# Transformer forward pass: attention, two expert layers, linear attention, final norm

A Trainium2 kernel in raw Bass, and a series of changes to it. Each change is traced through the code, then its result is given.

The kernel keeps the token blocks in `x` and `delta` in SBUF and runs its stages as blocks of per-engine instruction streams, ordered by explicit semaphores. In `attention` a preamble block transposes and folds the weights and normalises block 0. The main block then pipelines units of attention with a lead of three heads: TensorE forms scores, transposes and mixes, ScalarE takes exponentials, VectorE takes maxima and reciprocals, and Pool scales the probabilities and takes the inverse standard deviation. Many matmul operands are split into a high and a low part, and `product` sums three of the cross products in PSUM. Nearly all of the printed waits inside the `Fori` loops use `at(it, per, n)` so that counts grow with the iteration, and `Chain` counts the vector queue's own steps on `dve_step`.

## The inputs

The reference program's inputs, by name, type and shape:

~~~text
L0_attn_x: float32 [16, 256, 128]
L0_attn_w_qkv: float32 [128, 3072]
L0_attn_w_out: float32 [1024, 128]
L0_attn_b_out: float32 [128]
L0_ffn_sw1: float32 [128, 256]
L0_ffn_sw2: float32 [128, 256]
L0_ffn_sw3: float32 [256, 128]
L0_ffn_ew1: float32 [8, 128, 256]
L0_ffn_ew2: float32 [8, 128, 256]
L0_ffn_ew3: float32 [8, 256, 128]
L0_ffn_rw: float32 [128, 8]
L0_ffn_rb: float32 [8]
L1_attn_Wq: float32 [128, 128]
L1_attn_Wk: float32 [128, 128]
L1_attn_Wv: float32 [128, 128]
L1_attn_Wo: float32 [128, 128]
L1_attn_gw: float32 [1, 8]
L1_attn_sw: float32 [1, 8]
L1_ffn_gate_w: float32 [16, 128]
L1_ffn_gate_b: float32 [16]
L1_ffn_We1: float32 [16, 128, 64]
L1_ffn_be1: float32 [16, 64]
L1_ffn_We2: float32 [16, 64, 128]
L1_ffn_be2: float32 [16, 128]
L1_ffn_We3: float32 [16, 128, 64]
L1_ffn_be3: float32 [16, 64]
L1_ffn_ws1: float32 [128, 128]
L1_ffn_bs1: float32 [128]
L1_ffn_ws2: float32 [128, 128]
L1_ffn_bs2: float32 [128]
L1_ffn_ws3: float32 [128, 128]
L1_ffn_bs3: float32 [128]
~~~

## The kernel

This version passes the check below. Parts that the changes do not touch are left out, as marked.

~~~python
import numpy as np
import concourse.bass as bass
from concourse import mybir
from contextlib import ExitStack
F32 = mybir.dt.float32
F32R = mybir.dt.float32r
I32 = mybir.dt.int32
U32 = mybir.dt.uint32
ALU = mybir.AluOpType
ACT = mybir.ActivationFunctionType
AX = mybir.AxisListType.X
P = 128
TILES = 4
W = TILES * P
EPS = 1e-5
def at(it, per, n):
    return it * per + n
def as32(ap):
    return ap.bitcast(F32)
def product(pe, out, w, x, start=True, stop=True):
    (wh, wl), (xh, xl) = w, x
    pe.matmul(out, wh, xh, start=start, stop=False)
    pe.matmul(out, wh, xl, start=False, stop=False)
    return pe.matmul(out, wl, xh, start=False, stop=stop)
def wait_apart(eng, sem, n, passed):
    eng.wait_ge(sem, n).then_inc(passed, 1)
class Chain:
    def __init__(self, eng, sem, passed, per):
        self.passed = passed
        self.eng, self.sem, self.per, self.it, self.n, self.base = eng, sem, per, 0, 0, 0
    def begin(self, it):
        self.base, self.it, self.n = self.n, it, 0
    def link(self, ins, apart=False):
        ins.then_inc(self.sem, 1)
        self.n += 1
        n = at(self.it, self.per, self.base + self.n)
        if apart:
            wait_apart(self.eng, self.sem, n, self.passed)
        else:
            self.eng.wait_ge(self.sem, n)
    def step(self, ins):
        ins.then_inc(self.sem, 1)
        self.n += 1
    def end(self):
        assert self.n == self.per, (self.n, self.per)
def row_stats(ch, tiles, stats, mean_var, var_eps, ready):
    dve = ch.eng
    for t in range(TILES):
        ins = dve.bn_stats(stats[:, t, :], tiles(t))
        if t < TILES - 1:
            ch.step(ins)
    ch.link(ins, apart=True)
    for t in range(TILES):
        ins = dve.bn_aggr(mean_var[:, t, :], stats[:, t, :])
        if t < TILES - 1:
            ch.step(ins)
    ch.link(ins)
    dve.tensor_scalar(var_eps[:, :], mean_var[:, :, 1], EPS, None, ALU.add).then_inc(ready, 1)
def inverse_std(pool, var_eps, minus_half, rstd, ready, n_ready, done):
    pool.wait_ge(ready, n_ready)
    pool.tensor_tensor(rstd[:, :], var_eps[:, :], minus_half[:, 0:TILES], ALU.pow).then_inc(done, 1)
def normalised(dve, tiles_out, tiles_in, mean_var, rstd):
    for t in range(TILES):
        ins = dve.tensor_scalar(tiles_out(t), tiles_in(t), mean_var[:, t, 0:1], rstd[:, t:t + 1],
                                ALU.subtract, ALU.mult)
    return ins
class Norms:
    def __init__(self, sb, sem, tag):
        self.stats = sb(f"{tag}_stats", [P, TILES, 6], F32)
        self.mean_var = sb(f"{tag}_mean_var", [P, TILES, 2], F32)
        self.var_eps = sb(f"{tag}_var_eps", [P, TILES], F32)
        self.rstd = sb(f"{tag}_rstd", [P, TILES], F32)
        self.branch = sb(f"{tag}_branch", [P, W], F32)
        self.y = sb(f"{tag}_y", [P, W], F32)
        self.var_ready = sem(f"{tag}_var_ready")
# ... lines 76 to 79 left out
        self.yT_lo_ready = sem(f"{tag}_yT_lo_ready")
    def y_tile(self, t):
        return self.y[:, t * P:(t + 1) * P]
def add_branch(ch, nb, x_blk, delta_blk, it, n):
    dve = ch.eng
    row_stats(ch, lambda t: delta_blk[:, t * P:(t + 1) * P], nb.stats, nb.mean_var, nb.var_eps, nb.var_ready)
    def finish():
        dve.wait_ge(nb.rstd_ready, at(it, 4, 2 * n + 1))
        ch.link(normalised(dve, lambda t: nb.branch[:, t * P:(t + 1) * P],
                           lambda t: delta_blk[:, t * P:(t + 1) * P], nb.mean_var, nb.rstd))
        ch.link(dve.tensor_tensor(x_blk, x_blk, nb.branch[:, :], ALU.add), apart=True)
    return finish
def build(nc, a, out):
    x_in, w_qkv, w_out = a["L0_attn_x"], a["L0_attn_w_qkv"], a["L0_attn_w_out"]
    B, N, D = x_in.shape
    NT = B * N // P
    NBLK = NT // TILES
    INNER = w_out.shape[0]
    HEADS = 16
    DH = INNER // HEADS
# ... lines 100 to 102 left out
    ITS = NBLK // 2
    with ExitStack() as ctx:
        def sb(name, shape, dt):
            return ctx.enter_context(nc.sbuf_tensor(name, shape, dt))
        def sem(name):
            return ctx.enter_context(nc.semaphore(name))
# ... lines 109 to 113 left out
        bank = [ctx.enter_context(nc.psum_tensor(f"bank{i}", [P, W], F32)) for i in range(8)]
# ... lines 115 to 139 left out
def attention(nc, a, g):
    x, delta, ident, bank = g["x"], g["delta"], g["ident"], g["bank"]
    minus_half, b_out = g["minus_half"], g["b_out"]
    B, N, NBLK, INNER, HEADS, DH, ITS = (g[k] for k in ("B", "N", "NBLK", "INNER", "HEADS", "DH", "ITS"))
    x_loaded, attn_w_loaded, later_w_loaded = g["x_loaded"], g["attn_w_loaded"], g["later_w_loaded"]
    E0, HID, E1, INTER = g["E0"], g["HID"], g["E1"], g["INTER"]
    PAIRS = HEADS // 2
    SCALE = float(DH) ** -0.5
    ctx = ExitStack()
    with ctx:
        def sb(name, shape, dt):
            return ctx.enter_context(nc.sbuf_tensor(name, shape, dt))
        def sem(name):
            return ctx.enter_context(nc.semaphore(name))
# ... lines 154 to 161 left out
        c = [[sb(f"c_{k}{p}", [P, W], F32R) for k in ("hi", "lo")] for p in range(2)]
        outT = g["outT"]
        neg_max = sb("neg_max", [P, 2, 2], F32)
        row_sum = sb("row_sum", [P, 2, 2], F32)
        inv_sum = sb("inv_sum", [P, 2, 2], F32)
        z_bank, s_bank, t_bank, c_bank, o_bank, m_bank = bank[0], bank[1:3], bank[3:5], bank[5], bank[6], bank[7]
        z_done, z_hi_done, z_lo_done = sem("z_done"), sem("z_hi_done"), sem("z_lo_done")
        s_done, max_done, exp_done = sem("s_done"), sem("max_done"), sem("exp_done")
        inv_done, probs_ready = sem("inv_done"), sem("probs_ready")
        t_done, t_hi_done, t_lo_done = sem("t_done"), sem("t_hi_done"), sem("t_lo_done")
        c_done, c_hi_done, c_lo_done = sem("c_done"), sem("c_hi_done"), sem("c_lo_done")
        o_done, outT_done, back_done, delta_done = sem("o_done"), sem("outT_done"), sem("back_done"), sem("delta_done")
        y_lo_done, y_hi_done = sem("y_lo_done"), sem("y_hi_done")
        dve_step, passed = sem("dve_step"), sem("passed")
        UN = 2 * HEADS
        U2, H2 = 2 * UN, 2 * HEADS
        LEAD = 3
        def xt(it, n):
            return lambda t: x[:, it * 2 + n, t * P:(t + 1) * P]
        later = []
        xr = a["L0_attn_x"].rearrange("b n d -> (b n) d").rearrange("(m t p) d -> m p t d", p=P, t=TILES)
        dve_chain = Chain(nc.vector, dve_step, passed, 2 * 9)
        def stats_of(it, n):
            row_stats(dve_chain, xt(it, n), nb.stats, nb.mean_var, nb.var_eps, nb.var_ready)
        def make_y(it, n):
            dve = nc.vector
            dve.wait_ge(nb.rstd_ready, at(it, 2, n + 1))
            if n:
                dve.wait_ge(nb.y_transposed, at(it, 2, n))
                dve.wait_ge(y_lo_done, at(it, 2, n))
                dve.wait_ge(c_done, at(it, U2, UN * (n - 1) + 2))
            normalised(dve, nb.y_tile, xt(it, n), nb.mean_var, nb.rstd).then_inc(nb.y_ready, 1)
            dve.wait_ge(nb.y_ready, at(it, 2, n + 1))
            dve_chain.link(dve.tensor_copy(y_tok[n % 2][0][:, :], nb.y[:, :]))
            dve.sem_inc(y_hi_done, 1)
        def y_lo(it, n):
            nc.gpsimd.wait_ge(y_hi_done, at(it, 2, n + 1))
            nc.gpsimd.tensor_tensor(y_tok[n % 2][1][:, :], nb.y[:, :], as32(y_tok[n % 2][0][:, :]), ALU.subtract)\
                .then_inc(y_lo_done, 1)
        with ExitStack() as pctx:
            def psb(name, shape, dt):
                return pctx.enter_context(nc.sbuf_tensor(name, shape, dt))
            def psem(name):
                return pctx.enter_context(nc.semaphore(name))
            wqkv_sb = psb("wqkv_sb", [P, 3 * INNER], F32)
            wout_sb = psb("wout_sb", [P, PAIRS, P], F32)
            wT = psb("wT", [P, 3, PAIRS, P], F32)
# ... lines 209 to 219 left out
            with nc.Block() as block:
                @block.sync
                def _(sp):
                    sp.dma_start(x[:, 0, :].rearrange("p (t d) -> p t d", t=TILES), xr[0]).then_inc(x_loaded, 16)
                    sp.dma_start(wqkv_sb[:, :], a["L0_attn_w_qkv"]).then_inc(attn_w_loaded, 16)
                    sp.dma_start(wout_sb[:, :, :],
                                 a["L0_attn_w_out"].rearrange("(c p) n -> p c n", p=P)).then_inc(attn_w_loaded, 16)
                    with nc.allow_non_contiguous_dma(reason="a bias column"):
                        sp.dma_start(b_out[:, :], a["L0_attn_b_out"].rearrange("(p o) -> p o", o=1))\
                            .then_inc(attn_w_loaded, 16)
                @block.gpsimd
                def _(pool):
                    pool.memset(ident[:, :], 0.0).then_inc(ident_ready, 1)
                    pool.wait_ge(ident_ready, 1)
                    pool.affine_select(out=ident[:, :], in_=ident[:, :], compare_op=ALU.not_equal, fill=1.0,
                                       base=0, pattern=[[-1, P]], channel_multiplier=1).then_inc(ident_ready, 1)
                    pool.memset(g["be2"][:, :], 0.0).then_inc(ident_ready, 1)
                    pool.memset(minus_half[:, :], -0.5).then_inc(ident_ready, 1)
                    pool.memset(x[:, NBLK:, :], 0.0)
                    pool.memset(delta[:, NBLK + 1:, :], 0.0)
                    pool.memset(g["outT"][:, :], 0.0)
                    pool.wait_ge(ident_ready, 4)
                    inverse_std(pool, nb.var_eps, minus_half, nb.rstd, nb.var_ready, 1, nb.rstd_ready)
                    y_lo(0, 0)
                @block.tensor
                def _(pe):
                    pe.wait_ge(ident_ready, 2)
                    pe.wait_ge(attn_w_loaded, 48)
                    for j in range(3 * PAIRS):
                        ins = pe.transpose(bank[j // 4][:, j % 4 * P:(j % 4 + 1) * P], wqkv_sb[:, j * P:(j + 1) * P],
                                           ident[:, :])
                        if j % 4 == 3:
                            ins.then_inc(w_transposed, 1)
                    pe.wait_ge(w_copied, 3 * PAIRS // 4)
                    for j in range(2 * HEADS):
                        h = head_of(j % HEADS)
                        r = slice(DH * (h % 2), DH * (h % 2) + DH)
                        lhs, rhs = (wT[r, 0, h // 2, :], wT[r, 1, h // 2, :]) if j < HEADS else \
                            (wT[r, 2, h // 2, :], wout_sb[r, h // 2, :])
                        ins = pe.matmul(bank[j // 4][:, j % 4 * P:(j % 4 + 1) * P], lhs, rhs, start=True, stop=True)
                        if j % 4 == 3:
                            ins.then_inc(folded, 1)
                @block.scalar
                def _(act):
                    for j in range(3 * PAIRS // 4):
                        act.wait_ge(w_transposed, j + 1)
                        act.activation(wT[:, :, :, :].rearrange("p a c d -> p (a c d)")[:, j * W:(j + 1) * W],
                                       bank[j][:, :], ACT.Copy).then_inc(w_copied, 1)
                    for j in range(HEADS // 2):
                        act.wait_ge(folded, j + 1)
                        act.activation(bank_of(j, 0), bank[j][:, :].rearrange("p (h d) -> p h d", d=P), ACT.Copy,
                                       scale=SCALE if j < HEADS // 4 else 1.0).then_inc(fold_hi, 1)
                @block.vector
                def _(dve):
                    dve.wait_ge(x_loaded, 16)
                    stats_of(0, 0)
                    make_y(0, 0)
                    for j in range(HEADS // 2):
                        dve.wait_ge(fold_hi, j + 1)
                        dve.scalar_tensor_tensor(out=bank_of(j, 1), in0=bank[j][:, :].rearrange("p (h d) -> p h d", d=P),
                                                 scalar=SCALE if j < HEADS // 4 else 1.0, in1=as32(bank_of(j, 0)), op0=ALU.mult, op1=ALU.subtract).then_inc(fold_lo, 1)
        block = ctx.enter_context(nc.Block())
        @block.sync
        def _(sp):
            for m in range(1, NBLK):
                sp.dma_start(x[:, m, :].rearrange("p (t d) -> p t d", t=TILES), xr[m]).then_inc(x_loaded, 16)
            def column(v):
                return v.rearrange("(p o) -> p o", o=1)
            def load(dst, src):
# ... lines 289 to 327 left out
        def _(pe):
            def transpose_y(it, n):
                pe.wait_ge(nb.y_ready, at(it, 2, n + 1))
                if n:
                    pe.wait_ge(delta_done, at(it, 2, n))
                for t in range(TILES):
                    ins = pe.transpose(m_bank[:, t * P:(t + 1) * P], nb.y_tile(t), ident[:, :])
                ins.then_inc(nb.y_transposed, 1)
            def project(it, h):
                if h % HEADS == 0:
# ... lines 338 to 344 left out
            def scores(it, u):
# ... lines 346 to 349 left out
                if u >= 2:
                    pe.wait_ge(exp_done, at(it, U2, u - 1))
                keys = [k[:, b * N:(b + 1) * N] for k in yT[h // HEADS % 2]]
                for q in range(2):
# ... lines 354 to 356 left out
            def transpose_probs(it, u):
                pe.wait_ge(probs_ready, at(it, U2, u + 1))
                pe.wait_ge(t_hi_done, at(it, U2, u + 1))
                pe.wait_ge(t_lo_done, at(it, U2, u + 1))
                for q in range(2):
                    for k in range(2):
# ... lines 363 to 365 left out
            def mix(it, u):
                h, b = u // 2, u % 2
                pe.wait_ge(t_hi_done, at(it, U2, u + 3))
                pe.wait_ge(t_lo_done, at(it, U2, u + 3))
                if b == 0:
                    pe.wait_ge(c_hi_done, at(it, H2, h + 1))
                    pe.wait_ge(c_lo_done, at(it, H2, h + 1))
                for k in range(2):
                    s = slice((2 * b + k) * P, (2 * b + k + 1) * P)
                    ins = product(pe, c_bank[:, b * N:(b + 1) * N], [v[:, s] for v in y_tok[h // HEADS % 2]],
                                  [v[:, k * N:(k + 1) * N] for v in pT[u % 2]], start=(k == 0), stop=(k == 1))
                ins.then_inc(c_done, 1)
            def project_out(it, h):
                pe.wait_ge(c_hi_done, at(it, H2, h + 2))
# ... lines 380 to 384 left out
            def slot(it, h):
                project(it, h + 3)
                if h >= -1:
                    mix(it, 2 * h + 2)
                if h >= 0:
                    project_out(it, h)
                if h >= -2:
                    transpose_probs(it, 2 * h + 4)
                scores(it, 2 * h + 6)
                if h >= -1:
                    mix(it, 2 * h + 3)
                scores(it, 2 * h + 7)
                if h >= -2:
                    transpose_probs(it, 2 * h + 5)
# ... lines 399 to 417 left out
        def _(act):
            def yT_hi(it, n):
                act.wait_ge(nb.y_transposed, at(it, 2, n + 1))
                if n:
                    act.wait_ge(c_done, at(it, U2, UN * (n - 1) + 2))
                act.activation(yT[n % 2][0][:, :], m_bank[:, :], ACT.Copy).then_inc(nb.yT_hi_ready, 1)
            def z_hi(it, h):
                act.wait_ge(z_done, at(it, H2, h + 1))
                if h >= 2:
                    act.wait_ge(s_done, at(it, U2, 2 * h - 2))
                act.activation(z[h % 2][0][:, :], z_bank[:, :], ACT.Copy).then_inc(z_hi_done, 1)
            def exps(it, u):
                act.wait_ge(max_done, at(it, U2, u + 1))
                if u >= 2:
                    act.wait_ge(t_done, at(it, U2, u - 1))
                for q in range(2):
                    ins = act.activation(probs[u % 2][:, q * N:(q + 1) * N], s_bank[u % 2][:, q * N:(q + 1) * N],
                                         ACT.Exp, bias=neg_max[:, u % 2, q:q + 1],
                                         accum_out=row_sum[:, u % 2, q:q + 1])
                ins.then_inc(exp_done, 1)
            def pT_hi(it, u):
                act.wait_ge(t_done, at(it, U2, u + 1))
                act.wait_ge(c_done, at(it, U2, u + 1))
                act.activation(pT[u % 2][0][:, :], t_bank[u % 2][:, :], ACT.Copy).then_inc(t_hi_done, 1)
            def c_hi(it, h):
                act.wait_ge(c_done, at(it, U2, 2 * h + 4))
                act.wait_ge(o_done, at(it, H2, h + 1))
                act.activation(c[h % 2][0][:, :], c_bank[:, :], ACT.Copy).then_inc(c_hi_done, 1)
            act.sem_inc(t_hi_done, 2)
            act.sem_inc(c_hi_done, 1)
            act.sem_inc(outT_done, 1)
            def slot(it, h):
                z_hi(it, h + 3)
                if h >= -2:
                    exps(it, 2 * h + 5)
                    pT_hi(it, 2 * h + 4)
                if h >= -1:
                    c_hi(it, h + 1)
                exps(it, 2 * h + 6)
                if h >= -2:
                    pT_hi(it, 2 * h + 5)
            yT_hi(0, 0)
            for h in range(-LEAD, 0):
                slot(0, h)
            with act.Fori(0, ITS) as it:
                for p in range(2):
                    for j in range(HEADS):
                        slot(it, HEADS * p + j)
                        if j == 8:
                            yT_hi(it, p + 1)
                    act.wait_ge(o_done, at(it, H2, HEADS * (p + 1) + 2))
                    act.wait_ge(back_done, at(it, 2, p + 1))
                    act.activation(outT[:, :], o_bank[:, :], ACT.Identity, bias=b_out[:, 0:1]).then_inc(outT_done, 1)
        @block.gpsimd
        def _(pool):
            def norm_probs(it, u):
                wait_apart(pool, inv_done, at(it, U2, u + 1), passed)
                for q in range(2):
                    v = probs[u % 2][:, q * N:(q + 1) * N]
                    ins = pool.tensor_scalar(v, v, inv_sum[:, u % 2, q:q + 1], 1.0, ALU.mult, ALU.mult)
                ins.then_inc(probs_ready, 1)
            pool.sem_inc(c_done, 2)
            pool.sem_inc(o_done, 2)
            for u in range(2 * LEAD - 1):
                norm_probs(0, u)
            with pool.Fori(0, ITS) as it:
                for p in range(2):
                    for s in range(UN):
                        norm_probs(it, UN * p + s + 2 * LEAD - 1)
                        if s == 8:
                            inverse_std(pool, nb.var_eps, minus_half, nb.rstd, nb.var_ready, at(it, 2, p + 2),
                                        nb.rstd_ready)
                        if s == 13:
                            y_lo(it, p + 1)
        @block.vector
        def _(dve):
            ch = dve_chain
            def yT_lo(it, n):
                dve.wait_ge(nb.yT_hi_ready, at(it, 2, n + 1))
                dve.tensor_tensor(yT[n % 2][1][:, :], m_bank[:, :], as32(yT[n % 2][0][:, :]), ALU.subtract)\
                    .then_inc(nb.yT_lo_ready, 1)
            def z_lo(it, h):
                dve.wait_ge(z_hi_done, at(it, H2, h + 1))
                dve.tensor_tensor(z[h % 2][1][:, :], z_bank[:, :], as32(z[h % 2][0][:, :]), ALU.subtract)\
                    .then_inc(z_lo_done, 1)
            def maxima(it, u):
                dve.wait_ge(s_done, at(it, U2, u + 1))
                dve.tensor_reduce(neg_max[:, u % 2, :], s_bank[u % 2][:, :].rearrange("p (q k) -> p q k", q=2),
                                  AX, ALU.max, negate=True).then_inc(max_done, 1)
            def inverse_sums(it, u):
                dve.wait_ge(exp_done, at(it, U2, u + 1))
                dve.reciprocal(inv_sum[:, u % 2, :], row_sum[:, u % 2, :]).then_inc(inv_done, 1)
            def pT_lo(it, u):
                dve.wait_ge(t_hi_done, at(it, U2, u + 3))
                dve.tensor_tensor(pT[u % 2][1][:, :], t_bank[u % 2][:, :], as32(pT[u % 2][0][:, :]), ALU.subtract)\
                    .then_inc(t_lo_done, 1)
            def c_lo(it, h):
                dve.wait_ge(c_hi_done, at(it, H2, h + 2))
                dve.tensor_tensor(c[h % 2][1][:, :], c_bank[:, :], as32(c[h % 2][0][:, :]), ALU.subtract)\
                    .then_inc(c_lo_done, 1)
            dve.sem_inc(t_lo_done, 2)
            dve.sem_inc(c_lo_done, 1)
            yT_lo(0, 0)
            def slot(it, h):
                z_lo(it, h + 3)
                if h >= -1:
                    pT_lo(it, 2 * h + 3)
                if h >= -2:
                    inverse_sums(it, 2 * h + 5)
                maxima(it, 2 * h + 6)
                if h >= -2:
                    pT_lo(it, 2 * h + 4)
                if h >= -1:
                    c_lo(it, h + 1)
                inverse_sums(it, 2 * h + 6)
                maxima(it, 2 * h + 7)
            def store(it, n):
                wait_apart(dve, back_done, at(it, 2, n + 1), passed)
                dve.tensor_copy(delta[:, it * 2 + n, :], m_bank[:, :]).then_inc(delta_done, 1)
            for h in range(-LEAD, 0):
                slot(0, h)
            with dve.Fori(0, ITS) as it:
                ch.begin(it)
                for p in range(2):
                    for j in range(HEADS):
                        slot(it, HEADS * p + j)
                        if j == 1:
                            store(it, p)
                        if j == 3:
                            dve.wait_ge(x_loaded, 16 * NBLK)
                            stats_of(it, p + 1)
                        if j == 6:
                            make_y(it, p + 1)
                        if j == 8:
                            yT_lo(it, p + 1)
                ch.end()
            store(ITS, 0)
def split_weights(act, dve, pairs, hi_done, staged):
    for n, (raw, hi, lo) in enumerate(pairs):
        if act is not None:
            act.activation(hi, raw, ACT.Copy).then_inc(hi_done, 1)
        else:
            dve.wait_ge(hi_done, n + 1)
            dve.tensor_tensor(lo, raw, as32(hi), ALU.subtract).then_inc(staged, 1)
def experts(nc, a, g, layer):
    x, delta, ident, bank, minus_half = g["x"], g["delta"], g["ident"], g["bank"], g["minus_half"]
    NBLK, ITS = g["NBLK"], g["ITS"]
    E = g["E1"] if layer else g["E0"]
    LO = 32
    HALVES = 1 if layer else g["HID"] // P
    STEPS = E // 2 + 1 if layer else (E + 1) * HALVES
    SHARED = HALVES
    MAPS = (STEPS - SHARED) // HALVES
# ... lines 571 to 574 left out
    NLATER = 16 * g["n_later"]
    ctx = ExitStack()
    with ctx:
        def sb(name, shape, dt):
            return ctx.enter_context(nc.sbuf_tensor(f"{tag}_{name}", shape, dt))
        def sem(name):
            return ctx.enter_context(nc.semaphore(f"{tag}_{name}"))
# ... lines 582 to 595 left out
        with ExitStack() as pctx:
            made = pctx.enter_context(nc.semaphore(f"{tag}_made"))
            hi_done = pctx.enter_context(nc.semaphore(f"{tag}_hi_done"))
            lo_done = pctx.enter_context(nc.semaphore(f"{tag}_split"))
            gate_transposed = pctx.enter_context(nc.semaphore(f"{tag}_gate_transposed"))
            gate_copied = pctx.enter_context(nc.semaphore(f"{tag}_gate_copied"))
            small = pctx.enter_context(nc.semaphore(f"{tag}_small"))
# ... lines 603 to 613 left out
                def _(pool):
                    pool.memset(pick32[:, :, :], 0.0).then_inc(made, 1)
                    pool.iota(count[:, :], pattern=[[1, E]], base=0, channel_multiplier=0).then_inc(made, 1)
                    pool.memset(exp_base[:, :], float(np.e))
                    pool.memset(gate[:, :, :], 0.0)
                    if layer:
                        v = pick32[:, :, :].rearrange("e m (h i) -> e m h i", h=2)
                        pattern = [[2, MAPS], [1, 2], [0, P // 2]]
                    else:
                        v, pattern = pick32[:, :, :], [[1, MAPS], [0, P]]
                    for n, row in enumerate((0, LO)):
                        pool.wait_ge(made, 2 + n)
                        pool.affine_select(out=v, in_=v, compare_op=ALU.not_equal, fill=1.0, base=row,
                                           pattern=pattern, channel_multiplier=-1).then_inc(made, 1)
                    if layer:
                        pool.memset(before[:, :, :], 0.0).then_inc(made, 1)
                        pool.memset(after[:, :, :], 0.0).then_inc(made, 1)
                        pool.wait_ge(made, 6)
                        for t, sign in ((before, 1), (after, -1)):
                            v = t[:, :, :].rearrange("p t (i j) -> p t i j", j=4)
                            pool.affine_select(out=v, in_=v, compare_op=ALU.is_ge, fill=1.0, base=0,
                                               pattern=[[0, TILES], [-sign, 4], [sign, 4]],
                                               channel_multiplier=0).then_inc(made, 1)
                @block.tensor
                def _(pe):
                    pe.wait_ge(later_loaded(g), NLATER)
                    if layer:
                        pe.transpose(bank[0][:, 0:E], g["raw1_gate"][:, :], ident[0:E, 0:E]).then_inc(gate_transposed, 1)
                @block.scalar
                def _(act):
                    act.wait_ge(later_loaded(g), NLATER)
                    if layer:
                        act.wait_ge(gate_transposed, 1)
                        act.activation(gateT32[:, :], bank[0][:, 0:E], ACT.Copy).then_inc(gate_copied, 1)
                        act.wait_ge(gate_copied, 1)
                    split_weights(act, None, pairs, hi_done, lo_done)
                @block.vector
                def _(dve):
                    dve.wait_ge(later_loaded(g), NLATER)
                    dve.wait_ge(made, 4)
                    dve.tensor_copy(pick[:, :, :], pick32[:, :, :])
                    for t in range(TILES):
                        dve.tensor_copy(place[:, t, :], count[:, :])
                    split_weights(None, dve, pairs, hi_done, lo_done)
# ... lines 658 to 675 left out
        gate_bank = (bank[4], bank[7])
        a_done, b_done, silu_done, prod_done = sem("a_done"), sem("b_done"), sem("silu_done"), sem("prod_done")
        map_done, h_done, h_hi_done, h_lo_done = sem("map_done"), sem("h_done"), sem("h_hi_done"), sem("h_lo_done")
        down_done, outT_done, back_done, delta_done = sem("down_done"), sem("outT_done"), sem("back_done"), sem("delta_done")
        logit_done = sem("logit_done")
        gate_ready, gT_done, gT_hi_ready, gT_lo_ready = sem("gate_ready"), sem("gT_done"), sem("gT_hi_ready"), sem("gT_lo_ready")
        branch_ready, x_added = sem("branch_ready"), sem("x_added")
        diff_ready, exp_ready = sem("diff_ready"), sem("exp_ready")
        dve_step, passed = sem("dve_step"), sem("passed")
        S2, M2 = 2 * STEPS, 2 * MAPS
        (T_STATS1, T_RSTD1, T_BRANCH, T_ADD, T_STATS2, T_RSTD2, T_Y, T_YT, T_ROUTE, T_GATE, T_EXP, T_GT, AHEAD) = \
            (2, 2, 3, 4, 6, 7, 8, 0, 1, 1, 2, 6, 2) if layer else (0, 2, 3, 3, 4, 4, 5, 6, 7, 7, 10, 14, 1)
        T_OUT = 3 if layer else 2
        PARTS = 5
        block = ctx.enter_context(nc.Block())
        def gated(k):
            return k % STEPS >= SHARED
        def map_of(k):
            return k // STEPS * MAPS + (k % STEPS - SHARED) // HALVES
        def last_of(m):
            return m // MAPS * STEPS + SHARED + (m % MAPS + 1) * HALVES - 1
        logit_read = diff_ready
        @block.tensor
        def _(pe):
            def transpose_y(it, n):
                pe.wait_ge(nb.y_ready, at(it, 2, n + 1))
                if n and T_YT < T_OUT:
                    pe.wait_ge(gT_lo_ready, at(it, 2, n))
                elif n:
                    pe.wait_ge(delta_done, at(it, 2, n))
                for t in range(TILES):
                    ins = pe.transpose(m_bank[:, t * P:(t + 1) * P], nb.y_tile(t), ident[:, :])
                ins.then_inc(nb.y_transposed, 1)
            def route(it, n):
                pe.wait_ge(nb.yT_hi_ready, at(it, 2, n + 1))
# ... lines 711 to 734 left out
            def gate_map(it, k):
# ... lines 736 to 742 left out
                w = pick[:, (k % STEPS - SHARED) // HALVES, :]
                pe.matmul(gate_bank[map_of(k) % 2][:, :], w, gT[n % 2][:, :], start=True, stop=True).then_inc(map_done, 1)
            def down(it, k):
                s = k % STEPS
# ... lines 747 to 788 left out
        def _(act):
            def yT_hi(it, n):
                act.wait_ge(nb.y_transposed, at(it, 2, n + 1))
                if n:
                    act.wait_ge(down_done, at(it, S2, STEPS * (n - 1) + 1))
# ... lines 794 to 813 left out
            def store(it, n):
                act.wait_ge(back_done, at(it, 2, n + 1))
                act.activation(delta[:, it * 2 + n, :], m_bank[:, :], ACT.Copy).then_inc(delta_done, 1)
# ... lines 817 to 850 left out
        def _(pool):
            def h_lo(it, k):
                pool.wait_ge(h_hi_done, at(it, S2, k + 1))
                pool.tensor_tensor(h_w[k % 3][1][:, :], h[k % 3][:, :], as32(h_w[k % 3][0][:, :]), ALU.subtract)\
                    .then_inc(h_lo_done, 1)
            def rstd(it, n, second):
                inverse_std(pool, nb.var_eps, minus_half, nb.rstd, nb.var_ready, at(it, 4, 2 * n + 1 + second),
                            nb.rstd_ready)
            def add(it, n):
                pool.wait_ge(branch_ready, at(it, 2, n + 1))
                pool.tensor_tensor(x[:, it * 2 + n, :], x[:, it * 2 + n, :], nb.branch[:, :], ALU.add)\
# ... lines 862 to 887 left out
        def _(dve):
            ch = Chain(dve, dve_step, passed, 86 if layer else 58)
            def norm1(it, n):
                if n:
                    dve.wait_ge(nb.y_ready, at(it, 2, n))
                row_stats(ch, lambda t: delta[:, it * 2 + n + 1, t * P:(t + 1) * P], nb.stats, nb.mean_var,
                          nb.var_eps, nb.var_ready)
            def branch(it, n):
                dve.wait_ge(nb.rstd_ready, at(it, 4, 2 * n + 1))
                normalised(dve, lambda t: nb.branch[:, t * P:(t + 1) * P],
                           lambda t: delta[:, it * 2 + n + 1, t * P:(t + 1) * P], nb.mean_var, nb.rstd)\
                    .then_inc(branch_ready, 1)
            def make_y(it, n):
                dve.wait_ge(nb.rstd_ready, at(it, 4, 2 * n + 2))
                if n:
                    dve.wait_ge(nb.y_transposed, at(it, 2, n))
                normalised(dve, nb.y_tile, lambda t: x[:, it * 2 + n, t * P:(t + 1) * P], nb.mean_var, nb.rstd)\
                    .then_inc(nb.y_ready, 1)
            def norm2(it, n):
                wait_apart(dve, x_added, at(it, 2, n + 1), passed)
                row_stats(ch, lambda t: x[:, it * 2 + n, t * P:(t + 1) * P], nb.stats, nb.mean_var, nb.var_eps,
                          nb.var_ready)
            def yT_lo(it, n):
                dve.wait_ge(nb.yT_hi_ready, at(it, 2, n + 1))
                dve.tensor_tensor(yT[n % 2][1][:, :], m_bank[:, :], as32(yT[n % 2][0][:, :]), ALU.subtract)\
                    .then_inc(nb.yT_lo_ready, 1)
# ... lines 914 to 918 left out
            def top_two(values):
# ... lines 920 to 926 left out
                for i, count in enumerate((ch.step, ch.link)):
                    count(dve.tensor_tensor(hit[i][:, :, :], place[:, :, :],
                                            top_place[:, :, i:i + 1].to_broadcast([P, TILES, E]), ALU.is_equal))
            def routing0(it, n, part):
                if part == 0:
                    dve.wait_ge(logit_done, at(it, 2, n + 1))
# ... lines 933 to 941 left out
                if part == 4:
# ... lines 943 to 951 left out
                    ins.then_inc(gate_ready, 1)
            def routing1(it, n, part):
                if part == 0:
                    dve.wait_ge(logit_done, at(it, 2, n + 1))
# ... lines 956 to 1053 left out
def later_loaded(g):
    return g["later_w_loaded"]
def linear_attention(nc, a, g):
    x, delta, ident, bank, minus_half, raw = g["x"], g["delta"], g["ident"], g["bank"], g["minus_half"], g["raw_lin"]
    NBLK, ITS = g["NBLK"], g["ITS"]
    H, d = 16, 8
    KVN = H * d * d
    QKV = 3 * P
    PROJ = QKV + 2 * H
    NLATER = 16 * g["n_later"]
    ctx = ExitStack()
    with ctx:
        def sb(name, shape, dt):
            return ctx.enter_context(nc.sbuf_tensor(f"lin_{name}", shape, dt))
        def sem(name):
            return ctx.enter_context(nc.semaphore(f"lin_{name}"))
# ... lines 1070 to 1079 left out
        with nc.Block() as block:
            @block.gpsimd
            def _(pool):
                pool.memset(tri[:, :], 1.0).then_inc(made, 1)
                pool.memset(own[:, :], 1.0).then_inc(made, 1)
                pool.memset(ones[:, :], 1.0)
                pool.memset(o[1][:, :, :], 0.0)
                pool.wait_ge(made, 2)
                pool.affine_select(out=tri[:, :], in_=tri[:, :], compare_op=ALU.is_ge, fill=0.0, base=0,
                                   pattern=[[1, P]], channel_multiplier=-1)
                pool.affine_select(out=own[:, :], in_=own[:, :], compare_op=ALU.is_ge, fill=0.0, base=0,
                                   pattern=[[-d, H]], channel_multiplier=1).then_inc(made, 1)
                pool.wait_ge(made, 3)
                pool.affine_select(out=own[:, :], in_=own[:, :], compare_op=ALU.is_ge, fill=0.0, base=d - 1,
                                   pattern=[[d, H]], channel_multiplier=-1).then_inc(made, 1)
            @block.tensor
            def _(pe):
                for i in range(4):
                    ins = pe.transpose(bank[0][:, i * P:(i + 1) * P], raw[:, i, :], ident[:, :])
                ins.then_inc(folded, 1)
                pe.wait_ge(gated, 2)
                pe.matmul(bank[1][:, 0:H], raw[:, 1, :], sw_own[:, :], start=True, stop=True).then_inc(folded, 1)
            @block.vector
            def _(dve):
                dve.wait_ge(made, 4)
                dve.tensor_scalar(sw_own[:, :], own[:, :], g["sw"][:, 0:1], None, ALU.mult).then_inc(gated, 1)
                dve.tensor_scalar(proj32[:, QKV + H:], own[:, :], g["gw"][:, 0:1], None, ALU.mult).then_inc(gated, 1)
                dve.wait_ge(hi_done, 1)
                dve.tensor_tensor(proj_w[1][:, :], proj32[:, :], as32(proj_w[0][:, :]), ALU.subtract)
            @block.scalar
            def _(act):
                act.wait_ge(folded, 1)
                act.activation(proj32[:, 0:QKV], bank[0][:, 0:QKV], ACT.Copy).then_inc(copied, 1)
                act.activation(woT[:, :], bank[0][:, QKV:], ACT.Copy)
                act.wait_ge(folded, 2)
                act.activation(proj32[:, QKV:QKV + H], bank[1][:, 0:H], ACT.Copy).then_inc(copied, 1)
                act.wait_ge(copied, 2)
                act.wait_ge(gated, 2)
                act.activation(proj_w[0][:, :], proj32[:, :], ACT.Copy).then_inc(hi_done, 1)
# ... lines 1119 to 1146 left out
        def _(pe):
            def transpose_y(it, n):
                pe.wait_ge(nb.y_ready, at(it, 2, n + 1))
                if n:
                    pe.wait_ge(proj_read, at(it, T2, TILES * n))
                for t in range(TILES):
                    ins = pe.transpose(m_bank[:, t * P:(t + 1) * P], nb.y_tile(t), ident[:, :])
                ins.then_inc(nb.y_transposed, 1)
            def project(it, j):
                n, t = j // TILES, j % TILES
# ... lines 1157 to 1165 left out
            def cumulate(it, n):
# ... lines 1167 to 1172 left out
                pe.matmul(sum_bank[:, 0:TILES * H], tri[:, :], v, start=True, stop=False)
                pe.matmul(second, ones[:, :], first, start=False, stop=True).then_inc(sum_done, 1)
            def states(it, j):
                t = j % TILES
# ... lines 1177 to 1223 left out
        def _(act):
            def yT_hi(it, n):
                act.wait_ge(nb.y_transposed, at(it, 2, n + 1))
                if n:
                    act.wait_ge(proj_done, at(it, T2, TILES * n))
# ... lines 1229 to 1270 left out
        def _(pool):
            def rstd(it, n, second):
                inverse_std(pool, nb.var_eps, minus_half, nb.rstd, nb.var_ready, at(it, 4, 2 * n + 1 + second),
                            nb.rstd_ready)
            def outer(it, j):
                n, t = j // TILES, j % TILES
                pool.wait_ge(kw_ready, at(it, 2, n + 1))
                pool.wait_ge(s_done, at(it, T2, j + (1 if t % 2 else 2)))
                out = kv[:, t, :].rearrange("p (h k e) -> p h k e", k=d, e=d)
                k = kw[n % 2][:, t, :].rearrange("p (h k o) -> p h k o", k=d, o=1).to_broadcast([P, H, d, d])
# ... lines 1281 to 1314 left out
            def make_y(it, n):
                dve.wait_ge(nb.rstd_ready, at(it, 4, 2 * n + 2))
                if n:
                    dve.wait_ge(nb.y_transposed, at(it, 2, n))
                normalised(dve, nb.y_tile, lambda t: x[:, it * 2 + n, t * P:(t + 1) * P], nb.mean_var, nb.rstd)\
                    .then_inc(nb.y_ready, 1)
            def yT_lo(it, n):
                dve.wait_ge(nb.yT_hi_ready, at(it, 2, n + 1))
                dve.tensor_tensor(yT[1][:, :], m_bank[:, :], as32(yT[0][:, :]), ALU.subtract)\
                    .then_inc(nb.yT_lo_ready, 1)
# ... lines 1325 to 1391 left out
def finish(nc, g, out):
    x, delta, minus_half = g["x"], g["delta"], g["minus_half"]
    NBLK = g["NBLK"]
    with ExitStack() as ctx:
        def sb(name, shape, dt):
            return ctx.enter_context(nc.sbuf_tensor(f"fin_{name}", shape, dt))
        def sem(name):
            return ctx.enter_context(nc.semaphore(f"fin_{name}"))
# ... lines 1400 to 1409 left out
            def _(dve):
                ch = Chain(dve, dve_step, passed, 0)
                for m in range(NBLK):
                    row_stats(ch, lambda t: delta[:, m + 1, t * P:(t + 1) * P], stats[:, m], mean_var[:, m],
                              var_eps[:, m], var_ready)
                for m in range(NBLK):
                    dve.wait_ge(rstd_ready, m + 1)
                    ch.link(normalised(dve, lambda t: branch[m % 2][:, t * P:(t + 1) * P],
                                       lambda t: delta[:, m + 1, t * P:(t + 1) * P], mean_var[:, m], rstd[:, m]))
                    dve.tensor_tensor(x[:, m, :], x[:, m, :], branch[m % 2][:, :], ALU.add).then_inc(x_ready, 1)
            @block.gpsimd
            def _(pool):
                for m in range(NBLK):
                    inverse_std(pool, var_eps[:, m], minus_half, rstd[:, m], var_ready, m + 1, rstd_ready)
            @block.sync
            def _(sp):
                for m in range(NBLK):
                    sp.wait_ge(x_ready, m + 1)
                    sp.dma_start(o[m], x[:, m, :].rearrange("p (t d) -> p t d", t=TILES)).then_inc(out_stored, 16)
                sp.wait_ge(out_stored, 16 * NBLK)
_INS = ["L0_attn_x", "L0_attn_w_qkv", "L0_attn_w_out", "L0_attn_b_out", "L0_ffn_sw1", "L0_ffn_sw2", "L0_ffn_sw3",
# ... lines 1431 to 1434 left out
def kernel(**inputs):
# ... lines 1436 to 1441 left out
    for name in _INS:
        arr = _np.ascontiguousarray(inputs[name])
        arrays[f"in_{name}_dram"] = arr
        args[name] = nc.dram_tensor(f"in_{name}_dram", arr.shape, _mybir.dt.from_np(arr.dtype),
                                    kind="ExternalInput").ap()
    shape = inputs["L0_attn_x"].shape
    out = nc.dram_tensor("out_0_dram", shape, _mybir.dt.float32, kind="ExternalOutput").ap()
# ... lines 1449 to 1452 left out
~~~

## The check

Each version is built for the chip and then run in the instruction-level simulator with its race detector on. The run must end, and the outputs must be finite and agree with the reference within bounds. A version can fail by a data race (a PSUM bank conflict among them), a semaphore race, a deadlock, NaN or inf, wrong values, a read of memory that it has not written, or a refusal by the build. The simulator fills memory that was never written with NaN and refuses most reads of bytes that still belong to an earlier tile.

## Change 1, to the kernel above

~~~diff
--- before.py
+++ after.py
@@ -59,8 +59,8 @@
 def inverse_std(pool, var_eps, minus_half, rstd, ready, n_ready, done):
     pool.wait_ge(ready, n_ready)
     pool.tensor_tensor(rstd[:, :], var_eps[:, :], minus_half[:, 0:TILES], ALU.pow).then_inc(done, 1)
-def normalised(dve, tiles_out, tiles_in, mean_var, rstd):
-    for t in range(TILES):
+def normalised(dve, tiles_out, tiles_in, mean_var, rstd, tiles=range(TILES)):
+    for t in tiles:
         ins = dve.tensor_scalar(tiles_out(t), tiles_in(t), mean_var[:, t, 0:1], rstd[:, t:t + 1],
                                 ALU.subtract, ALU.mult)
     return ins
@@ -171,7 +171,7 @@
         t_done, t_hi_done, t_lo_done = sem("t_done"), sem("t_hi_done"), sem("t_lo_done")
         c_done, c_hi_done, c_lo_done = sem("c_done"), sem("c_hi_done"), sem("c_lo_done")
         o_done, outT_done, back_done, delta_done = sem("o_done"), sem("outT_done"), sem("back_done"), sem("delta_done")
-        y_lo_done, y_hi_done = sem("y_lo_done"), sem("y_hi_done")
+        half_y_ready, y_lo_done, y_hi_done = sem("half_y_ready"), sem("y_lo_done"), sem("y_hi_done")
         dve_step, passed = sem("dve_step"), sem("passed")
         UN = 2 * HEADS
         U2, H2 = 2 * UN, 2 * HEADS
@@ -180,20 +180,35 @@
             return lambda t: x[:, it * 2 + n, t * P:(t + 1) * P]
         later = []
         xr = a["L0_attn_x"].rearrange("b n d -> (b n) d").rearrange("(m t p) d -> m p t d", p=P, t=TILES)
-        dve_chain = Chain(nc.vector, dve_step, passed, 2 * 9)
-        def stats_of(it, n):
-            row_stats(dve_chain, xt(it, n), nb.stats, nb.mean_var, nb.var_eps, nb.var_ready)
-        def make_y(it, n):
-            dve = nc.vector
-            dve.wait_ge(nb.rstd_ready, at(it, 2, n + 1))
-            if n:
-                dve.wait_ge(nb.y_transposed, at(it, 2, n))
-                dve.wait_ge(y_lo_done, at(it, 2, n))
-                dve.wait_ge(c_done, at(it, U2, UN * (n - 1) + 2))
-            normalised(dve, nb.y_tile, xt(it, n), nb.mean_var, nb.rstd).then_inc(nb.y_ready, 1)
-            dve.wait_ge(nb.y_ready, at(it, 2, n + 1))
-            dve_chain.link(dve.tensor_copy(y_tok[n % 2][0][:, :], nb.y[:, :]))
-            dve.sem_inc(y_hi_done, 1)
+        dve_chain = Chain(nc.vector, dve_step, passed, 2 * 8)
+        def norm(it, n, part):
+            dve, tile = nc.vector, xt(it, n)
+            if part == 0:
+                for t in (0, 1):
+                    dve_chain.step(dve.bn_stats(nb.stats[:, t, :], tile(t)))
+            if part == 1:
+                dve_chain.step(dve.bn_stats(nb.stats[:, 2, :], tile(2)))
+                dve_chain.link(dve.bn_stats(nb.stats[:, 3, :], tile(3)), apart=True)
+            if part == 2:
+                for t in range(TILES):
+                    (dve_chain.link if t == TILES - 1 else dve_chain.step)(
+                        dve.bn_aggr(nb.mean_var[:, t, :], nb.stats[:, t, :]))
+                dve.tensor_scalar(nb.var_eps[:, :], nb.mean_var[:, :, 1], EPS, None, ALU.add)\
+                    .then_inc(nb.var_ready, 1)
+            if part == 3:
+                dve.wait_ge(nb.rstd_ready, at(it, 2, n + 1))
+                if n:
+                    dve.wait_ge(nb.y_transposed, at(it, 2, n))
+                    dve.wait_ge(y_lo_done, at(it, 2, n))
+                normalised(dve, nb.y_tile, tile, nb.mean_var, nb.rstd, (0, 1)).then_inc(half_y_ready, 1)
+            if part == 4:
+                normalised(dve, nb.y_tile, tile, nb.mean_var, nb.rstd, (2, 3)).then_inc(nb.y_ready, 1)
+            if part == 5:
+                if n:
+                    dve.wait_ge(c_done, at(it, U2, UN * (n - 1) + 2))
+                dve.wait_ge(half_y_ready, at(it, 2, n + 1))
+                dve.wait_ge(nb.y_ready, at(it, 2, n + 1))
+                dve.tensor_copy(y_tok[n % 2][0][:, :], nb.y[:, :]).then_inc(y_hi_done, 1)
         def y_lo(it, n):
             nc.gpsimd.wait_ge(y_hi_done, at(it, 2, n + 1))
             nc.gpsimd.tensor_tensor(y_tok[n % 2][1][:, :], nb.y[:, :], as32(y_tok[n % 2][0][:, :]), ALU.subtract)\
@@ -272,8 +287,8 @@
                 @block.vector
                 def _(dve):
                     dve.wait_ge(x_loaded, 16)
-                    stats_of(0, 0)
-                    make_y(0, 0)
+                    for part in range(6):
+                        norm(0, 0, part)
                     for j in range(HEADS // 2):
                         dve.wait_ge(fold_hi, j + 1)
                         dve.scalar_tensor_tensor(out=bank_of(j, 1), in0=bank[j][:, :].rearrange("p (h d) -> p h d", d=P),
@@ -543,12 +558,11 @@
                         slot(it, HEADS * p + j)
                         if j == 1:
                             store(it, p)
-                        if j == 3:
+                        if j == 2:
                             dve.wait_ge(x_loaded, 16 * NBLK)
-                            stats_of(it, p + 1)
-                        if j == 6:
-                            make_y(it, p + 1)
-                        if j == 8:
+                        if 2 <= j < 8:
+                            norm(it, p + 1, j - 2)
+                        if j == 9:
                             yT_lo(it, p + 1)
                 ch.end()
             store(ITS, 0)
~~~

The change splits the attention norm on the vector queue into six parts issued over successive slots, writes `nb.y` in two halves with a new semaphore `half_y_ready`, and moves `yT_lo` one slot later. Two things are to be checked: whether both halves of `nb.y` are written before any engine reads them, and whether the waits in `inverse_std` and `y_lo` can be met at their unchanged Pool positions.

Part 3 writes tiles 0 and 1 of `nb.y`; part 4 writes tiles 2 and 3 and increments `nb.y_ready`. The vector queue is a strict FIFO, and in the kernel above, which passes, the increment on the last of the four `tensor_scalar` instructions already stands for all four. So `transpose_y`, waiting on `nb.y_ready`, follows both halves. Part 5 waits for both counters, each one per norm, and its copy carries the `y_hi_done` that `y_lo` needs. Before overwriting, part 3 waits for `nb.y_transposed` and `y_lo_done`. The chain counts 2 + 2 + 4 = 8 per norm, matching `2 * 8`.

Vector slot j needs `norm_probs` only through 2j + 4: `pT_lo(it, 2 * h + 4)` and `exps(it, 2 * h + 6)` need that transpose, and `scores(it, 2 * h + 7)` precedes the next one. For p = 0, Pool's s == 8 follows `norm_probs` 13; `var_ready` follows slot 4, which needs 12. At s == 13 Pool has issued 18; the copy follows slot 7, which needs 18. Part 5's `c_done` wait covers mixes of a finished half. Both Pool waits are met, and p = 1 adds 32 to every index.

Verdict: it passes the check.

Result: the version passed the check.

## Change 2, to the kernel above

~~~diff
--- before.py
+++ after.py
@@ -517,6 +517,9 @@
                     .then_inc(c_lo_done, 1)
             dve.sem_inc(t_lo_done, 2)
             dve.sem_inc(c_lo_done, 1)
+            dve.wait_ge(x_loaded, 16 * NBLK)
+            stats_of(0, 0)
+            make_y(0, 0)
             yT_lo(0, 0)
             def slot(it, h):
                 z_lo(it, h + 3)
@@ -544,7 +547,6 @@
                         if j == 1:
                             store(it, p)
                         if j == 3:
-                            dve.wait_ge(x_loaded, 16 * NBLK)
                             stats_of(it, p + 1)
                         if j == 6:
                             make_y(it, p + 1)
~~~

The change issues `stats_of(0, 0)` and `make_y(0, 0)` in the vector queue of the main block as well, and moves the wait for all of `x_loaded` ahead of the loop. Two things are to be checked: whether the counts of `var_ready`, `y_ready` and `y_hi_done` match what their waiters expect, and whether every write of `nb.y` is ordered against the transposes in `transpose_y`.

The preamble's vector body already calls `stats_of(0, 0)` and `make_y(0, 0)`, so `var_ready`, `nb.y_ready` and `y_hi_done` each stand at 1. The second pair raises each to 2. In the loop, `inverse_std` waits for `at(it, 2, p + 2)` = 2, and `transpose_y` and `y_lo` for n = 1 wait for 2 as well. Block 0's increments therefore release block 1's waiters, which is a fault. `dve_chain` stays right, since `begin` takes 18 as its base.

An earlier fault lies ahead of the loop. `transpose_y` for n = 0 waits only for `nb.y_ready` 1, which the preamble supplied. Its transposes run in the main block: the preamble's tensor body has none of `nb.y`, and `yT_hi(0, 0)` waits for their `nb.y_transposed`.

Meanwhile the new `make_y(0, 0)` finds `rstd_ready` already at 1, and `if n:` skips the `nb.y_transposed` wait. `normalised` writes `nb.y` while the transposes may still read it, and no line orders the two. The rewritten values are the same, but the unordered write is a data race.

Verdict: it fails with a data race.

Result: the version failed with a data race.

~~~text
RaceCondition: Single-core race (core 0)
WRITE(l0a_y) without proper synchronization with prior op READ(l0a_y) which is PE instruction #57, but this WRITE is only synchronized with PE instructions through #56.
Prior Instruction I-297 :  PE Matmult wait:S[l0a_y_ready]>=1 out=[dt.float32@bank7_set:[[512, 128], [1, 128]]] in=[dt.float32@ident_set:[[128, 128], [1, 128]], dt.float32@l0a_y_set:[[512, 128], [1, 128]]] start_tensor_calc=True stop_tensor_calc=True is_transpose=True tile_size=(128, 128) tile_position=(0, 0) 
[cut]
~~~

## Change 3, to the kernel above

This one passes the check and is taken as given; a later change starts from it.

~~~diff
--- before.py
+++ after.py
@@ -685,7 +685,7 @@
         S2, M2 = 2 * STEPS, 2 * MAPS
         (T_STATS1, T_RSTD1, T_BRANCH, T_ADD, T_STATS2, T_RSTD2, T_Y, T_YT, T_ROUTE, T_GATE, T_EXP, T_GT, AHEAD) = \
             (2, 2, 3, 4, 6, 7, 8, 0, 1, 1, 2, 6, 2) if layer else (0, 2, 3, 3, 4, 4, 5, 6, 7, 7, 10, 14, 1)
-        T_OUT = 3 if layer else 2
+        T_OUT = 2 if layer else 2
         PARTS = 5
         block = ctx.enter_context(nc.Block())
         def gated(k):
~~~

## Change 4, on top of change 1

~~~diff
--- before.py
+++ after.py
@@ -499,10 +499,10 @@
                 for p in range(2):
                     for s in range(UN):
                         norm_probs(it, UN * p + s + 2 * LEAD - 1)
-                        if s == 8:
+                        if s == 10:
                             inverse_std(pool, nb.var_eps, minus_half, nb.rstd, nb.var_ready, at(it, 2, p + 2),
                                         nb.rstd_ready)
-                        if s == 13:
+                        if s == 18:
                             y_lo(it, p + 1)
         @block.vector
         def _(dve):
~~~

The change moves `inverse_std` from step 8 to step 10 and `y_lo` from step 13 to step 18 of the Pool loop in attention. Two things are to be checked: whether the `norm_probs` calls now ahead of `inverse_std` need only `inv_done` counts issued before the vector queue waits on `rstd_ready`, and whether `y_lo` fills its `y_tok` half before `mix` reads it.

Pool reaches s == 10 after `norm_probs` 15 (for p = 0), which waits for `inv_done` 16. Vector slot j issues `inverse_sums` 2j + 5 and 2j + 6, so index 15 belongs to slot 5. In the version it starts from, the vector queue waits for `rstd_ready` in part 3, at j == 5 after `slot` 5, when indices through 16 are issued. Slot 5 itself needs `norm_probs` only through 14, and `var_ready` was raised after slot 4. So Pool gets to `inverse_std`, and the vector wait is met.

`y_lo` at s == 18 follows `norm_probs` 23, fed by slot 9, and needs `y_hi_done` from part 5 at j == 7. The vector queue next waits for `y_lo_done` only in the following half.

`mix` first reads the new `y_tok` half at u = 32. Before that, TensorE passes `transpose_probs` 32, which waits for `probs_ready` 33 from `norm_probs` 32 at s == 27. By the Trainium skill's GPSIMD page, each core finishes its share of one instruction before starting the next, and completion needs all eight cores. `probs_ready` 33 therefore implies `y_lo` is complete.

Verdict: it passes the check.

Result: the version passed the check.

## Change 5, on top of change 3

~~~diff
--- before.py
+++ after.py
@@ -234,11 +234,10 @@
                     pool.affine_select(out=ident[:, :], in_=ident[:, :], compare_op=ALU.not_equal, fill=1.0,
                                        base=0, pattern=[[-1, P]], channel_multiplier=1).then_inc(ident_ready, 1)
                     pool.memset(g["be2"][:, :], 0.0).then_inc(ident_ready, 1)
-                    pool.memset(minus_half[:, :], -0.5).then_inc(ident_ready, 1)
+                    pool.memset(minus_half[:, :], -0.5)
                     pool.memset(x[:, NBLK:, :], 0.0)
                     pool.memset(delta[:, NBLK + 1:, :], 0.0)
                     pool.memset(g["outT"][:, :], 0.0)
-                    pool.wait_ge(ident_ready, 4)
                     inverse_std(pool, nb.var_eps, minus_half, nb.rstd, nb.var_ready, 1, nb.rstd_ready)
                     y_lo(0, 0)
                 @block.tensor
~~~

The change removes the `ident_ready` increment from the memset of `minus_half` and the Pool wait for a count of 4 ahead of `inverse_std`. Two things are to be checked: whether every remaining wait on `ident_ready` can be met by the increments that are left, and whether the memset of `minus_half` is ordered before the `ALU.pow` instruction that reads it.

Three increments of `ident_ready` remain: the memset of `ident`, its `affine_select`, and the memset of `g["be2"]`. The printed waits that remain ask for 1 on Pool, before `affine_select`, and 2 on TensorE. Both are met.

The memset of `minus_half` now increments nothing. Pool goes on through the memsets of `x`, `delta` and `g["outT"]` to `inverse_std`, which waits for `var_ready` 1 and issues the `ALU.pow` instruction reading `minus_half[:, 0:TILES]`. `var_ready` comes from the vector queue, whose `stats_of(0, 0)` depends on `x_loaded` and on its own `dve_step` counts, and on nothing Pool does. Pool's only other wait ahead of that instruction is for `ident_ready` 1, which covers the first memset alone. No wait covers the memset of `minus_half`.

The read of `minus_half` is therefore unordered against its write, which is a data race. The Trainium skill's GPSIMD page describes the stale read for partitions that a different core wrote; here each core reads partitions it filled itself, so what is broken is the detector's rule, not a case that page shows harming a chip.

Verdict: it fails with a data race.

Result: the version failed with a data race.

~~~text
RaceCondition: Single-core race (core 0)
READ(minus_half) without proper synchronization with prior op WRITE(minus_half) which is Pool instruction #9, but this READ is only synchronized with Pool instructions through #5.
Prior Instruction I-64 :  PL Memset out=[dt.float32@minus_half_set:[[4, 128], [1, 4]]] mode=Const constant=3204448256 
Current Instruction I-69 :  PL TensorTensor wait:S[l0a_var_ready]>=1 out=[dt.float32@l0a_rstd_set:[[4, 128], [1, 4]]] in=[dt.float32@l0a_var_eps_set:[[4, 128], [1, 4]], dt.float32@minus_half_set:[[4, 128], [1, 4]]] op=AluOpType.pow  update:S[l0a_rstd_ready]++1
~~~
